# A change to a kernel

A Trainium2 kernel in raw Bass. Each change is traced through the code before it is run; then its result is given, and at the end why.

## The reference

~~~python
import numpy as np
import jax
import jax.numpy as jnp
def _softmax(x, axis=-1):
    return jax.nn.softmax(x, axis=axis)
def _gelu(x):
    return jax.nn.gelu(x, approximate=True)
def _silu(x):
    return jax.nn.silu(x)
def _sigmoid(x):
    return jax.nn.sigmoid(x)
def _layernorm(x, axis=-1, eps=1e-05):
    m = jnp.mean(x, axis=axis, keepdims=True)
    v = jnp.var(x, axis=axis, keepdims=True)
    return (x - m) / jnp.sqrt(v + eps)
def _scatter_add(tgt, idx, src, axis=0):
    return tgt.at[idx].add(src)
def _segment_sum(src, seg, n):
    return jax.ops.segment_sum(src, seg, n)
kernel_name = 'mk_gnn_ffn_d1_gnn_r8_6e35b1'
def setup_inputs(seed: int=0):
    np.random.seed(seed)
    _w = jnp.asarray
    def _rec_inputs():
        import jax
        import jax.numpy as jnp
        _gk = jax.random.key(seed)
        x = -0.0003019 + 1 * jax.random.normal(jax.random.fold_in(_gk, 1), (1250, 1024), jnp.float32)
        src = jax.random.randint(jax.random.fold_in(_gk, 2), (20000,), 0, 1250, jnp.int32)
        dst = jnp.minimum((1250 * jax.random.uniform(jax.random.fold_in(_gk, 3), (20000,)) ** 2.0).astype(jnp.int32), 9999)
        _o = jnp.argsort(dst, stable=True)
        src = src[_o]
        dst = dst[_o]
        return (x, src, dst)
    x, src, dst = _rec_inputs()
    def _L0_gnn_setup():
        import jax, jax.numpy as jnp
        import numpy as np
        N = 2500
        E = 40000
        D_IN = 1024
        D_OUT = 1024
        key = jax.random.key(seed)
        k1, k2, k3, k4 = jax.random.split(key, 4)
        x = jax.random.normal(k1, (N, D_IN), dtype=jnp.float32)
        edge_index = jax.random.randint(k2, (2, E), 0, N, dtype=jnp.int64)
        W = jax.random.normal(k3, (D_OUT, D_IN), dtype=jnp.float32) * (1.0 / np.sqrt(D_IN))
        b = jax.random.normal(k4, (D_OUT,), dtype=jnp.float32) * 0.01
        return {'x': x, 'edge_index': edge_index, 'W': W, 'b': b}
    _L0_gnn_all = _L0_gnn_setup()
    _L0_gnn_in = {k: v for k, v in _L0_gnn_all.items() if k in ('W', 'b')}
    del _L0_gnn_all
    def _L0_ffn_setup():
        import jax, jax.numpy as jnp
        import numpy as np
        EPS = 1e-05
        def _quantize(W):
            gamma = jnp.mean(jnp.abs(W))
            return jnp.clip(jnp.round(W / (gamma + EPS)), -1.0, 1.0)
        key = jax.random.key(seed)
        k_x, k_w1, k_b1, k_w2, k_b2 = jax.random.split(key, 5)
        n_embd = 1024
        d_ff = 4 * n_embd
        B, S = (4, 512)
        bound1 = 1.0 / np.sqrt(n_embd)
        bound2 = 1.0 / np.sqrt(d_ff)
        x = jax.random.normal(k_x, (B, S, n_embd), dtype=jnp.float32)
        W1 = jax.random.uniform(k_w1, (d_ff, n_embd), jnp.float32, -bound1, bound1)
        b1 = jax.random.uniform(k_b1, (d_ff,), jnp.float32, -bound1, bound1)
        W2 = jax.random.uniform(k_w2, (n_embd, d_ff), jnp.float32, -bound2, bound2)
        b2 = jax.random.uniform(k_b2, (n_embd,), jnp.float32, -bound2, bound2)
        return {'x': x, 'W1': W1, 'b1': b1, 'W2': W2, 'b2': b2}
    _L0_ffn_all = _L0_ffn_setup()
    _L0_ffn_in = {k: v for k, v in _L0_ffn_all.items() if k in ('W1', 'b1', 'W2', 'b2')}
    del _L0_ffn_all
    return {'x': x, 'src': src, 'dst': dst, 'L0_gnn_W': _L0_gnn_in['W'], 'L0_gnn_b': _L0_gnn_in['b'], 'L0_ffn_W1': _L0_ffn_in['W1'], 'L0_ffn_b1': _L0_ffn_in['b1'], 'L0_ffn_W2': _L0_ffn_in['W2'], 'L0_ffn_b2': _L0_ffn_in['b2']}
def reference(x, src, dst, L0_gnn_W, L0_gnn_b, L0_ffn_W1, L0_ffn_b1, L0_ffn_W2, L0_ffn_b2):
    import jax
    import jax.numpy as jnp
    def _L0_gnn_ref(x, edge_index, W, b):
        import jax, jax.numpy as jnp
        import numpy as np
        N = 2500
        E = 40000
        D_IN = 1024
        D_OUT = 1024
        num_nodes = x.shape[0]
        self_idx = jnp.arange(num_nodes, dtype=edge_index.dtype)
        ei = jnp.concatenate([edge_index, jnp.stack([self_idx, self_idx], axis=0)], axis=1)
        row, col = (ei[0], ei[1])
        h = jnp.einsum('nd,od->no', x, W) + b
        deg = jnp.zeros((num_nodes,), dtype=h.dtype).at[row].add(1.0)
        deg_inv_sqrt = deg ** (-0.5)
        norm = deg_inv_sqrt[row] * deg_inv_sqrt[col]
        msg = norm[:, None] * h[col]
        out = jax.ops.segment_sum(msg, row, num_segments=num_nodes)
        return out
    def _L0_ffn_ref(x, W1, b1, W2, b2):
        import jax, jax.numpy as jnp
        import numpy as np
        EPS = 1e-05
        def _quantize(W):
            gamma = jnp.mean(jnp.abs(W))
            return jnp.clip(jnp.round(W / (gamma + EPS)), -1.0, 1.0)
        Wq1 = _quantize(W1)
        Wq2 = _quantize(W2)
        h = jax.nn.relu(jnp.einsum('bsd,fd->bsf', x, Wq1) + b1)
        out = jnp.einsum('bsf,df->bsd', h, Wq2) + b2
        return out
    edge_index = jnp.stack([src, dst])
    x = x + _L0_gnn_ref(_layernorm(x, axis=-1), edge_index, L0_gnn_W, L0_gnn_b)
    x = x + _L0_ffn_ref(_layernorm(x, axis=-1)[None], L0_ffn_W1, L0_ffn_b1, L0_ffn_W2, L0_ffn_b2)[0]
    return x
_drawn_inputs = setup_inputs
def setup_inputs(seed=0):
    import zlib
    import numpy as np
    out = dict(_drawn_inputs(seed))
    spreads = {}
    factors = {'L0_gnn_b': 7.337, 'L0_ffn_b1': 64.0, 'L0_ffn_b2': 64.0}
    for name, (base, spread) in spreads.items():
        noise = np.random.default_rng([zlib.crc32(name.encode()), seed]).standard_normal(out[name].shape)
        drawn = base * np.exp(spread * noise) if base else spread * noise
        out[name] = jnp.asarray(drawn.astype(out[name].dtype))
    for name, factor in factors.items():
        out[name] = (out[name] * factor).astype(out[name].dtype)
    return out
~~~

## The kernel

This version passes the check below. Parts that the changes do not touch are left out, as marked.

~~~python
from contextlib import ExitStack
import concourse.bass as bass
from concourse import mybir
F32 = mybir.dt.float32
F16 = mybir.dt.float16
BF16 = mybir.dt.bfloat16
F8 = mybir.dt.float8e4
I32 = mybir.dt.int32
ALU = mybir.AluOpType
ACT = mybir.ActivationFunctionType
AX = mybir.AxisListType
P = 128
NODES = 1250
EDGES = 20000
D = 1024
F = 4096
TILE = 125
NT = NODES // TILE
ET = EDGES // TILE
GROUP = 4
EG = ET // GROUP
KD = D // P
KF = F // P
HALF = D // 2
# ... lines 25 to 28 left out
DIGIT = 256.0
DIGIT_MAX = 127
EXPONENT = 0x7F800000
ROUND = 12582912.0
THIRD = 417
# ... lines 34 to 39 left out
FIELD = 2 ** FIELD_BITS
SHIFT = NT * MAX_STEPS + 2 * NT
BLOCKS = ((0, 500), (500, 500), (1000, 250))
WCH = D
# ... lines 44 to 54 stand in the diff
A_DST = A_SRC + (SLOTS + 1) * SLOT_S
A_DIGITS = A_DST + SLOTS * SLOT_D + SLOTS % 2
B_H = 0
B_C = 2 * NT * D
B_CLO = B_C + NT * COLS
B_IOTA = B_CLO + NT * COLS // 2 + 1
# ... lines 61 to 65 left out
B_SIZE = B_HID + KF * 2 * BLOCKS[0][1]
TURN_BANK, H_BANK, C_BANK, SUM_BANK = 0, 2, 4, 7
AGG_BANKS = (4, 2)
UP_BANKS = (6, 7, 2, 3)
DOWN_BANKS = (4, 0)
def gnn_ffn(nc, x, src_t, dst_t, dst_g, wg_t, bg, w1_t, b1, w2_t, b2, out):
    ctx = ExitStack()
    with ctx:
        def sb(name, shape, dt):
            return ctx.enter_context(nc.sbuf_tensor(name, shape, dt))
        def sem(name):
            return ctx.enter_context(nc.semaphore(name))
        area_a = sb("area_a", [P, A_SIZE], F16)
        area_b = sb("area_b", [P, B_SIZE], F16)
        xt = sb("xt", [P, 2, D], F32)
        xn = sb("xn", [P, 2, D], F32)
        ev = sb("ev", [P, 2, D], F32)
        raw = sb("raw", [P, RAW, WCH], F32)
        brow = sb("brow", [P, D], F32)
        ident = sb("ident", [P, P], F32)
        ones = sb("ones", [P, P], F32)
# ... lines 87 to 95 stand in the diff
        wg_junk = area_a[:, A_WG:A_SIZE].bitcast(BF16)
        w1q = area_a[:, A_WG:A_SIZE].bitcast(F8).rearrange("p (k f) -> p k f", k=KD)
        wg_raw = area_b[:, 0:2 * KD * D].bitcast(F32).rearrange("p (k n) -> p k n", k=KD)
        h = area_b[:, B_H:B_C].rearrange("p (s j n) -> p s j n", s=2, j=NT)
        ct = area_b[:, B_C:B_CLO].rearrange("p (j n) -> p j n", j=NT)
        ct_lo = area_b[:, B_CLO:B_CLO + NT * COLS // 2].bitcast(F8).rearrange("p (j n) -> p j n", j=NT)
# ... lines 102 to 104 left out
        digits = area_a[:, A_DIGITS:A_DIGITS + 8 * SLOT_S].bitcast(F32).rearrange(
            "p (u s n) -> p u s n", u=2, s=2)[:, :, :, 0:THIRD]
        spare = area_a[:, A_WG - 2 * WCH:A_WG].bitcast(F32)
        one_self = one_src[:, SLOTS, :]
        iota = area_b[:, B_IOTA:B_IOTA + THIRD]
        idx = area_b[:, B_IDX:B_IOTA_DST].bitcast(F32).rearrange("p (a c) -> p a c", a=4)
        src_col, src_third, src_value = idx[:, 0, :], idx[:, 1, :], idx[:, 2, :]
# ... lines 112 to 123 stand in the diff
        b_run = B_REST + P + 4 * NCH
        run = area_b[:, b_run:b_run + 8 * (NT + 1)].bitcast(F32).rearrange("p (a s t) -> p a s t", a=2, s=2)
# ... lines 126 to 132 stand in the diff
        entry = sb("entry", [P, NT + 1], F32)
        def col(a, n=1):
            return small[:, a:a + n]
        edge_max, edge_min = col(0), col(1)
        rel_a, rel_b = col(2, NT), col(12, NT)
        votes, voted = col(22, 2 * NT), col(42, 2 * NT)
        deg, dinv = col(62, NT), col(72, NT)
        h_scale, out_scale = rel_a, rel_b
        peak, peak_all = col(82), col(83)
        deg_max = col(1)
# ... lines 143 to 158 left out
        edges_in, bg_in, b1_in, b2_in = sem("edges_in"), sem("bg_in"), sem("b1_in"), sem("b2_in")
        wg_in = [sem(f"wg_in{s}") for s in range(WG_LOADS)]
        x_in = [sem("x_in0"), sem("x_in1")]
        raw_in = [sem(f"raw_in{r}") for r in range(RAW + 3)]
        iota_done, pcol_done, votes_in, votes_done = sem("iota_done"), sem("pcol_done"), sem("votes_in"), sem("votes_done")
# ... lines 164 to 170 stand in the diff
            sem("deg_done"), sem("deg_root"), sem("peak_in"), sem("peak_done"), sem("degrees_done"))
        var_done, std_done, xn_done = sem("var_done"), sem("std_done"), sem("xn_done")
        turned, turned_hi, ln_done = sem("turned"), sem("turned_hi"), sem("ln_done")
        hot = [[sem(f"hot{s}{v}") for v in range(2)] for s in range(2)]
        hot_free = [[sem(f"hot_free{s}{v}") for v in range(2)] for s in range(2)]
        self_done, self_used = sem("self_done"), sem("self_used")
        c_done, c_hi, c_out = sem("c_done"), sem("c_hi"), sem("c_out")
        c_split, c_low = sem("c_split"), sem("c_low")
        h_done, h_out, h_hi, h_ready = sem("h_done"), sem("h_out"), sem("h_hi"), sem("h_ready")
        h_scaled, wg_scaled = sem("h_scaled"), sem("wg_scaled")
        agg_done, x1_done, x1b_done = sem("agg_done"), sem("x1_done"), sem("x1b_done")
        x1b_stored = [sem("x1b_stored0"), sem("x1b_stored1")]
        w_summed, w_sum_in, w_sum, thr_done = sem("w_summed"), sem("w_sum_in"), sem("w_sum"), sem("thr_done")
        w_sign, w_quant = sem("w_sign"), sem("w_quant")
        up_done, hid_hi = sem("up_done"), sem("hid_hi")
        up_free, relu_free = sem("up_free"), sem("relu_free")
        down_done, res_in, out_done = (
            sem("down_done"), [sem("res_in0"), sem("res_in1")], sem("out_done"))
        stored = [sem("stored0"), sem("stored1")]
        dve_step, parted, masked, moved = sem("dve_step"), sem("parted"), sem("masked"), sem("moved")
# ... lines 191 to 210 left out
        SUMS = [7] * 6 + [6] * 3 + [4]
# ... lines 212 to 245 left out
        def store_out(sp, i):
            sp.wait_ge(out_done, i + 3)
            sp.dma_start(out[i * TILE:(i + 1) * TILE, :], ev[0:TILE, i % 2, :]).then_inc(stored[i % 2], 16)
        @block.sync
        def _(sp):
            sent = [0]
            def load_chunk():
                n = sent[0]
                if slot_last[n] is not None:
                    kind, last = order[slot_last[n]]
                    sp.wait_ge(w_summed if kind == "sum" else w_quant, last + 1)
                elif slot_of[n] > RAW:
                    sp.wait_ge(x1b_stored[slot_of[n] - RAW - 1], 16 * NT // 2)
                sp.dma_start(stages[slot_of[n]], chunk_src(order[n][1])).then_inc(raw_in[slot_of[n]], 16)
                sent[0] += 1
            def load_x(k):
                t = k % NT
                if 2 <= k < NT + 2:
                    sp.wait_ge(xn_done, k - 1)
                elif k >= NT + 2:
                    sp.wait_ge(x1_done, k - NT - 1)
                sp.dma_start(xt[0:TILE, k % 2, :], x[t * TILE:(t + 1) * TILE, :]).then_inc(x_in[k % 2], 16)
            sp.dma_start(idx_i[0:TILE, 0:ET], src_t).then_inc(edges_in, 16)
            sp.dma_start(idx_i[0:TILE, ET:2 * ET], dst_t).then_inc(edges_in, 16)
            sp.dma_start(idx_g[0:EG, :], dst_g).then_inc(edges_in, 16)
            for s in range(WG_LOADS):
                if s == 2:
                    load_x(0)
                sp.dma_start(wg_raw[:, s * WG_K:(s + 1) * WG_K, :],
                             wg_t[s * WG_K * P:(s + 1) * WG_K * P, :].rearrange("(k p) n -> p k n", p=P)
                             ).then_inc(wg_in[s], 16)
# ... lines 277 to 289 stand in the diff
            for i in range(NT):
                if 1 <= i < NT - 1:
                    load_x(NT + i + 1)
                for _ in range(QUANTS[i]):
                    load_chunk()
            for _ in range(2 * NCH - EARLY):
                load_chunk()
            for s in range(2):
                sp.wait_ge(x1b_stored[s], 16 * NT // 2)
            for i in range(NT):
                if i < 2:
                    sp.wait_ge(x1_done, NT)
                else:
                    sp.wait_ge(out_done, i + 1)
                sp.dma_start(xt[0:TILE, i % 2, :], x1b[i * TILE:(i + 1) * TILE, :]).then_inc(res_in[i % 2], 16)
# ... lines 305 to 308 left out
            for s in range(2):
                sp.wait_ge(stored[s], 16 * NT // 2)
        @block.gpsimd
        def _(pool):
            nc.gpsimd.iota(tile_start[:, :], pattern=[[TILE, NT]], base=0, channel_multiplier=0,
                           allow_small_or_imprecise_dtypes=True).then_inc(pcol_done, 1)
            nc.gpsimd.iota(pcol[:, :], pattern=[[1, 1]], base=0, channel_multiplier=1,
                           allow_small_or_imprecise_dtypes=True).then_inc(pcol_done, 1)
            nc.gpsimd.iota(iota[:, :], pattern=[[1, THIRD]], base=0, channel_multiplier=0,
# ... lines 318 to 324 stand in the diff
            pool.wait_ge(peak_in, 1)
            nc.gpsimd.partition_all_reduce(peak_all, peak, P, bass.bass_isa.ReduceOp.max).then_inc(peak_done, 1)
            for k in range(KD):
                pool.wait_ge(wg_hi_done, k + 1)
                nc.gpsimd.tensor_tensor(wg[:, 1, k, :], wg_raw[:, k, :], wg[:, 0, k, :],
                                        ALU.subtract).then_inc(wg_done, 1)
            def ln_low(k):
                pool.wait_ge(turned_hi, k + 1)
                nc.gpsimd.tensor_tensor(
                    norm(k, 1), xn[:, k % 2, 0:KD * TILE].rearrange("p (b n) -> p b n", b=KD),
                    norm(k, 0), ALU.subtract).then_inc(ln_done, 1)
            def h_parts(t):
                pool.wait_ge(h_scaled, t + 1)
                nc.gpsimd.tensor_copy(h[0:TILE, 0, t, :], ev[0:TILE, t % 2, :]).then_inc(h_hi, 1)
                pool.wait_ge(h_hi, t + 1)
                nc.gpsimd.tensor_tensor(h[0:TILE, 1, t, :], ev[0:TILE, t % 2, :], h[0:TILE, 0, t, :],
                                        ALU.subtract).then_inc(h_ready, 1)
            ln_low(0)
# ... lines 343 to 349 stand in the diff
                    nc.gpsimd.tensor_tensor(digits[0:TILE, t % 2, 1, :], digits[0:TILE, t % 2, 1, :],
# ... lines 351 to 356 stand in the diff
                if i == NT - 1:
                    ln_low(NT + i - 1)
                pool.wait_ge(xn_done, NT + i + 1)
                nc.gpsimd.tensor_tensor(ev[0:TILE, i % 2, :], ev[0:TILE, i % 2, :], brow[0:TILE, :],
                                        ALU.add).then_inc(x1b_done, 1)
                pool.wait_ge(x1b_done, i + 1)
                pool.dma_start(x1b[i * TILE:(i + 1) * TILE, :], ev[0:TILE, i % 2, :]).then_inc(x1b_stored[i % 2], 16)
# ... lines 364 to 367 left out
        def _(act):
# ... lines 369 to 372 left out
            def ln_hi(k):
                act.wait_ge(turned, k + 1)
                turned_ps = ps[:, TURN_BANK:TURN_BANK + 2, 0:4 * TILE]
                nc.scalar.activation(xn[:, k % 2, 0:KD * TILE].rearrange("p (a n) -> p a n", a=2), turned_ps, ACT.Copy)
                if k == NT:
                    act.wait_ge(h_done, NT)
                nc.scalar.activation(norm(k, 0).rearrange("p (a b) n -> p a b n", a=2),
                                     turned_ps.rearrange("p a (b n) -> p a b n", b=4),
                                     ACT.Copy).then_inc(turned_hi, 1)
            act.wait_ge(eps_set, 1)
# ... lines 383 to 392 left out
            nc.scalar.activation(wg_junk[:, KD * D + KF:KD * D + KF + D], brow[:, :], ACT.Square,
                                 accum_out=part[:, 3:4]).then_inc(squares_done, 1)
            act.wait_ge(sumsq_done, 1)
            nc.scalar.activation(root, sumsq, ACT.Sqrt).then_inc(root_done, 1)
            ln_std(0)
# ... lines 398 to 404 stand in the diff
                nc.scalar.activation(wg_raw[:, k, :], wg_raw[:, k, :], ACT.Copy, scale=s_w).then_inc(wg_scaled, 1)
                act.wait_ge(wg_scaled, 2 * k + 2)
                act.sem_inc(wg_hi_done, 1)
            ln_hi(0)
            ln_std(1)
            def sum_chunks(first, number):
                for n in range(first, first + number):
                    chunk = wait_chunk(act, "sum", n)
                    nc.scalar.activation(chunk, chunk, ACT.Abs,
                                         accum_out=wabs[:, n // NCH, n % NCH:n % NCH + 1]).then_inc(w_summed, 1)
            def h_scale_up(t):
                act.wait_ge(h_out, t + 1)
                nc.scalar.activation(ev[0:TILE, t % 2, :], ev[0:TILE, t % 2, :], ACT.Copy,
                                     scale=h_scale[0:TILE, t:t + 1]).then_inc(h_scaled, 1)
            act.wait_ge(hot_used, DEG_CHUNKS)
            act.wait_ge(degrees_done, 1)
            largest = load_peak(act)
            n = 0
            for t in range(NT):
                if t >= 1:
# ... lines 425 to 432 stand in the diff
                                         scale=1.0 / DIGIT)
                    act.wait_ge(c_low, t + 1)
                    nc.scalar.activation(ct[0:TILE, t, 0:THIRD], digits[0:TILE, t % 2, 1, :], ACT.Copy,
                                         scale=DIGIT).then_inc(c_hi, 1)
                with act.If(largest > DIGIT_MAX):
                    act.wait_ge(c_done, t + 1)
                    for r in range(THIRDS):
# ... lines 440 to 446 stand in the diff
                w = m // NCH
                if m == 0:
                    act.wait_ge(thr_done, 1)
                    act.wait_ge(h_done, NT)
# ... lines 451 to 471 left out
            for b, (first, number) in enumerate(BLOCKS):
                if b:
                    act.wait_ge(down_done, first // TILE)
                if b == 0:
                    for f in range(KF):
# ... lines 477 to 481 left out
                        if f == 0 or f == 2:
                            act.wait_ge(ln_done, 2 * NT - 1 + f // 2)
# ... lines 484 to 489 left out
        def _(dve):
            steps, parts = [0], [0]
            def settle(ins):
                steps[0] += 1
                ins.then_inc(dve_step, 1)
                dve.wait_ge(dve_step, steps[0])
            nc.vector.memset(small[:, :], 0.0)
            nc.vector.memset(ones[:, :], 1.0)
            nc.vector.memset(eps[:, :], EPS * LNS ** -2).then_inc(eps_set, 1)
            dve.wait_ge(eps_set, 1)
# ... lines 500 to 513 left out
            nc.vector.tensor_scalar(votes[0:EG, NT:2 * NT], rel_a[0:EG, :], peak[0:EG, :], None,
                                    ALU.mult).then_inc(votes_in, 1)
# ... lines 516 to 519 left out
            def ln_stats(k):
# ... lines 521 to 526 left out
                for b in range(2):
                    last = nc.vector.bn_stats(stats[0:TILE, s, 6 * b:6 * b + 6], rows[:, b * HALF:(b + 1) * HALF])
                settle(last)
                nc.vector.bn_aggr(mean_var[0:TILE, s, :], stats[0:TILE, s, :]).then_inc(var_done, 1)
            def ln_apply(k):
# ... lines 532 to 534 left out
                if k >= 2:
                    dve.wait_ge(ln_done, k - 1)
                rows = xt[0:TILE, s, :] if k < NT else ev[0:TILE, s, :]
                nc.vector.tensor_scalar(xn[0:TILE, s, :], rows, mean_var[0:TILE, s, 0:1], rstd[0:TILE, s:s + 1],
                                        ALU.subtract, ALU.mult).then_inc(xn_done, 1)
            dve.wait_ge(iota_done, 2)
# ... lines 541 to 567 stand in the diff
            settle(nc.vector.tensor_tensor(last_group, last_group, first_group, ALU.subtract))
            steps_all = last_group
            settle(nc.vector.tensor_scalar(steps_all, last_group, 0.5, 0.25, ALU.mult, ALU.add))
            settle(nc.vector.tensor_scalar(steps_all, steps_all, 2.0, ROUND, ALU.max, ALU.add))
            settle(nc.vector.tensor_scalar(steps_all, steps_all, -ROUND, None, ALU.add))
            settle(nc.vector.tensor_scalar(rel_a, steps_all, -2.0, float(EG), ALU.mult, ALU.add))
# ... lines 574 to 580 left out
            while shift <= NT:
                nc.vector.tensor_copy(run[:, 1 - a, :, 0:shift], run[:, a, :, 0:shift])
                settle(nc.vector.tensor_tensor(run[:, 1 - a, :, shift:NT + 1], run[:, a, :, shift:NT + 1],
                                               run[:, a, :, 0:NT + 1 - shift], ALU.add))
                a, shift = 1 - a, 2 * shift
            settle(nc.vector.tensor_scalar(first_group, first_group, float(SHIFT), None, ALU.add))
            nc.vector.memset(entry[:, NT:NT + 1], 0.0)
            settle(nc.vector.scalar_tensor_tensor(entry[:, 0:NT], run[:, a, 0, 0:NT], -2.0, first_group,
                                                  ALU.mult, ALU.add))
# ... lines 590 to 595 stand in the diff
            nc.vector.tensor_copy(sumsq[:, 0:2], ps[:, H_BANK + 1, 0:2])
            nc.vector.tensor_copy(sumsq[:, 2:3], part[:, 3:4]).then_inc(sumsq_done, 1)
            dve.wait_ge(root_done, 1)
            settle(nc.vector.scalar_tensor_tensor(root[:, 2:3], root[:, 0:1], D ** 0.5, root[:, 2:3],
                                                  ALU.mult, ALU.add))
# ... lines 601 to 603 left out
            settle(nc.vector.tensor_scalar(bound.bitcast(I32), bound.bitcast(I32), EXPONENT, None,
                                           ALU.bitwise_and))
            settle(nc.vector.reciprocal(back, bound))
            nc.vector.tensor_scalar(scal[:, 0:3], back, TOP, None, ALU.mult)
            nc.vector.tensor_scalar(scal[:, 3:6], bound, 1.0 / TOP, None, ALU.mult)
            nc.vector.tensor_scalar(s_psum_h, bound[:, 0:1], 1.0 / (TOP * LNS), None, ALU.mult)
# ... lines 610 to 631 stand in the diff
            dve.wait_ge(peak_done, 1)
            nc.vector.tensor_copy(small_i[:, NT + 1:NT + 2], peak_all).then_inc(degrees_done, 1)
            def weight_sum(w):
                dve.wait_ge(w_summed, NCH * (w + 1))
                nc.vector.tensor_reduce(part[:, w:w + 1], wabs[:, w, :], AX.X, ALU.add).then_inc(w_sum_in, 1)
            def threshold(w):
# ... lines 638 to 640 left out
                nc.vector.tensor_scalar(thr[:, w:w + 1], thr[:, w:w + 1], 0.5, None, ALU.mult).then_inc(thr_done, 1)
            def h_leave(t):
                dve.wait_ge(h_done, t + 1)
# ... lines 644 to 647 left out
                for b in range(2):
                    last = nc.vector.scalar_tensor_tensor(
                        ev[0:TILE, t % 2, b * HALF:(b + 1) * HALF], ps[0:TILE, H_BANK + b, :], s_psum_h[0:TILE, :],
                        brow[0:TILE, b * HALF:(b + 1) * HALF], ALU.mult, ALU.add)
                last.then_inc(h_out, 1)
            def one_hots(base, start, end, s, waited):
                with dve.Fori(start, end) as step:
                    for v in range(2):
# ... lines 656 to 661 left out
                        for g in range(GROUP):
                            slot = (2 * s + v) * GROUP + g
                            last = nc.vector.tensor_scalar(one_src[0:TILE, slot, :], iota[0:TILE, :],
# ... lines 665 to 667 left out
                        last.then_inc(hot[s][v], 1)
            def self_hot(n):
                if n:
                    dve.wait_ge(self_used, n)
                nc.vector.tensor_scalar(one_self[0:TILE, :], iota[0:TILE, :], src_col[0:TILE, ET + t:ET + t + 1],
                                        src_value[0:TILE, ET + t:ET + t + 1],
                                        ALU.is_equal, ALU.mult).then_inc(self_done, 1)
            dve.wait_ge(degrees_done, 1)
            largest = load_peak(dve)
            for t in range(NT):
# ... lines 678 to 680 left out
                nc.vector.tensor_scalar(dst_rel[0:TILE, :], dst_16[0:TILE, :], -float(t * TILE), None,
                                        ALU.add).then_inc(moved, 1)
# ... lines 683 to 687 left out
                with dve.If(largest > DIGIT_MAX):
                    for r in range(THIRDS):
# ... lines 690 to 692 left out
                        nc.vector.tensor_scalar(src_value[0:TILE, :], src_third[0:TILE, :], float(r), None,
                                                ALU.is_equal).then_inc(masked, 1)
# ... lines 695 to 711 left out
                with dve.If(largest <= DIGIT_MAX):
# ... lines 713 to 719 left out
                    nc.vector.tensor_scalar(ct[0:TILE, t, THIRD:2 * THIRD], rest, ROUND, -ROUND,
                                            ALU.add, ALU.add).then_inc(c_split, 1)
# ... lines 722 to 729 left out
                if t + 1 < NT:
# ... lines 731 to 733 left out
                    base = bases(dve, following, before, end)
# ... lines 735 to 739 left out
            def quantise(m):
                w, chunk = m // NCH, stages[slot_of[place["quant", m]]]
# ... lines 742 to 745 left out
            for i in range(NT):
# ... lines 747 to 752 left out
                for b in range(2):
                    last = nc.vector.scalar_tensor_tensor(
                        ev[0:TILE, i % 2, b * HALF:(b + 1) * HALF], ps[0:TILE, AGG_BANKS[i % 2] + b, :],
                        out_scale[0:TILE, i:i + 1], xt[0:TILE, i % 2, b * HALF:(b + 1) * HALF], ALU.mult, ALU.add)
                last.then_inc(x1_done, 1)
# ... lines 758 to 765 left out
            def hid_low(before, f, u, number):
                dve.wait_ge(hid_hi, before + 1)
                nc.vector.tensor_tensor(hid[:, bass.ds(f, 1), 1, 0:number], relu_tile(u, number),
                                        hid[:, bass.ds(f, 1), 0, 0:number], ALU.subtract).then_inc(relu_free, 1)
            for b, (first, number) in enumerate(BLOCKS):
# ... lines 771 to 783 left out
                for i in range(first // TILE, (first + number) // TILE):
# ... lines 785 to 790 left out
                    for c in range(2):
                        last = nc.vector.scalar_tensor_tensor(
                            ev[0:TILE, i % 2, c * HALF:(c + 1) * HALF], ps[0:TILE, DOWN_BANKS[i % 2] + c, :],
                            i_hid[0:TILE, :], xt[0:TILE, i % 2, c * HALF:(c + 1) * HALF], ALU.mult, ALU.add)
                    last.then_inc(out_done, 1)
        @block.tensor
        def _(pe):
            for s in range(2):
                for v in range(2):
                    pe.sem_inc(hot_free[s][v], 1)
            pe.sem_inc(up_free, 4)
            pe.sem_inc(relu_free, 4)
# ... lines 803 to 816 stand in the diff
            def turn(k):
                pe.wait_ge(xn_done, k + 1)
                if k >= 1:
                    pe.wait_ge(turned_hi, k)
                for b in range(KD):
                    last = nc.tensor.transpose(ps[:, TURN_BANK + b // 4, (b % 4) * TILE:(b % 4 + 1) * TILE],
                                               xn[0:TILE, k % 2, b * P:(b + 1) * P], ident[0:TILE, 0:TILE])
# ... lines 824 to 842 stand in the diff
            largest = load_peak(pe)
            def self_counts(n, bank):
                pe.wait_ge(self_done, n + 1)
                nc.tensor.matmul(ps[0:TILE, bank, 0:THIRD], ident16[0:TILE, 0:TILE], one_self[0:TILE, :],
                                 start=True, stop=False, skip_group_check=True).then_inc(self_used, 1)
            def edge_counts(start, end, s, waited, bank):
                with pe.Fori(start, end) as step:
                    for v in range(2):
                        pe.wait_ge(hot[s][v], waited + step + 1)
                        for g in range(GROUP):
                            slot = (2 * s + v) * GROUP + g
                            last = nc.tensor.matmul(ps[0:TILE, bank, 0:THIRD], one_dst[0:TILE, 2 * s + v, :, g],
                                                    one_src[0:TILE, slot, :], start=False, stop=False,
                                                    skip_group_check=True)
                        last.then_inc(hot_free[s][v], 1)
            for t in range(NT):
                with pe.If(largest <= DIGIT_MAX):
                    if t >= 3:
                        pe.wait_ge(c_out, t - 2)
# ... lines 862 to 867 stand in the diff
                        pe.wait_ge(c_out, t)
                    for r in range(THIRDS):
# ... lines 870 to 878 stand in the diff
                    first_product(t)
                if t + 1 < NT:
                    before, end = end, load_tile(pe, t + 2)[1]
# ... lines 882 to 886 left out
            def aggregate(i, counts, j, start, stop):
                for s in range(2):
                    for c in range(2):
                        last = nc.tensor.matmul(ps[0:TILE, AGG_BANKS[i % 2] + c, :],
# ... lines 891 to 897 left out
            def aggregate_tiles(i, tiles):
                for j in tiles:
                    last = aggregate(i, ct, j, j == 0, j == NT - 1)
# ... lines 901 to 906 left out
                    if j == NT - 1:
                        last.then_inc(agg_done, 1)
# ... lines 909 to 911 left out
            pe.wait_ge(h_out, NT)
# ... lines 913 to 924 left out
            for b, (first, number) in enumerate(BLOCKS):
                if b == 0:
                    pe.wait_ge(ln_done, NT + number // TILE)
                if b == 1:
                    pe.wait_ge(ln_done, 2 * NT)
                for f in range(KF):
# ... lines 931 to 935 left out
                    if b == 0 and f % (WCH // P) == 0:
                        pe.wait_ge(w_quant, KD * (f * P // WCH + 1))
                    for k in range(KD):
                        for s in range(2):
                            last = nc.tensor.matmul(ps[:, UP_BANKS[f % 4], 0:number], w1q[:, k, f * P:(f + 1) * P],
                                                    ln_t[:, s, k, first:first + number],
                                                    start=(k == 0 and s == 0), stop=(k == KD - 1 and s == 1))
                    last.then_inc(up_done, 1)
# ... lines 944 to 946 left out
                for i in tiles:
# ... lines 948 to 950 left out
                    for f in range(KF):
# ... lines 952 to 955 left out
                        for s in range(2):
                            for c in range(2):
                                last = nc.tensor.matmul(ps[0:TILE, DOWN_BANKS[i % 2] + c, :],
# ... lines 959 to 962 left out
                    last.then_inc(down_done, 1)
# ... lines 964 to 988 left out
~~~

## The check

Each version is built for the chip and then run in the instruction-level simulator with its race detector on. The run must end, and the outputs must be finite and agree with the reference within bounds. A version can fail by a data race, a semaphore race, a deadlock, NaN or inf, wrong values, a read of memory that it has not written, or a refusal by the build. The simulator fills memory that was never written with NaN and refuses most reads of bytes that still belong to an earlier tile.

## Change 1, to the kernel above

~~~diff
--- before.py
+++ after.py
@@ -44,11 +44,13 @@
 NCH = D * F // (P * WCH)
 WG_LOADS = 4
 WG_K = KD // WG_LOADS
-WG_BEFORE = 3
+AMID, AFTER = range(2), range(2, KD)
+WG_BEFORE = 6
 RAW = 3
-DEG_TILES = 16
+LOW = 32
+HIGH = -(-NODES // LOW)
+DEG_TILES = 32
 DEG_CHUNKS = ET // DEG_TILES
-DEG_RING = 6
 A_WG = 2 * KD * NODES
 A_SIZE = A_WG + 2 * KD * D
 A_SRC = 4 * KD * TILE
@@ -87,9 +89,11 @@
         pcol = sb("pcol", [P, 1], F32)
         b1s = sb("b1s", [P, KF], F32)
         small = sb("small", [P, 96], F32)
+        deg_rows = sb("deg_rows", [HIGH, LOW], F32)
         small_i = sb("small_i", [P, NT + 2], I32)
         ps = ctx.enter_context(nc.psum_tensor("ps", [P, 8, 512], F32))
         x1b = nc.dram_tensor("x1b", (NODES, D), F32).ap()
+        degrees = nc.dram_tensor("degrees", (HIGH * LOW, 1), F32).ap()
         ln_t = area_a[:, 0:A_WG].rearrange("p (s k n) -> p s k n", s=2, k=KD)
         ln_r = area_a[:, 0:A_SRC].rearrange("p (u s k n) -> p u s k n", u=2, s=2, k=KD)
         wg = area_a[:, A_WG:A_SIZE].rearrange("p (s k n) -> p s k n", s=2, k=KD)
@@ -112,12 +116,14 @@
         dst_16 = idx[:, 3, 0:ET // 2].bitcast(F16)
         dst_rel = idx[:, 3, ET // 2:ET].bitcast(F16)
         iota_dst = area_b[:, B_IOTA_DST:B_REST].rearrange("p (n g) -> p n g", g=GROUP)
-        hot_size = DEG_TILES * TILE
-        hot_lo = area_b[:, B_C:B_C + DEG_RING * hot_size].rearrange("p (r n c) -> p r n c", r=DEG_RING, c=DEG_TILES)
-        b_rep = B_C + DEG_RING * hot_size
-        iota_rep = area_b[:, b_rep:b_rep + hot_size].rearrange("p (n c) -> p n c", c=DEG_TILES)
-        hot_hi = area_b[:, b_rep + hot_size:b_rep + hot_size + ET * NT].rearrange("p (c n) -> p c n", c=ET)
-        src_lo = area_b[:, b_rep + hot_size + ET * NT:b_rep + hot_size + ET * NT + ET]
+        b_hi = B_C + DEG_CHUNKS * LOW * DEG_TILES
+        b_rep = b_hi + DEG_CHUNKS * HIGH * DEG_TILES
+        b_src = b_rep + HIGH * DEG_TILES
+        hot_lo = area_b[:, B_C:b_hi].rearrange("p (r n c) -> p r n c", r=DEG_CHUNKS, c=DEG_TILES)
+        hot_hi = area_b[:, b_hi:b_rep].rearrange("p (r n c) -> p r n c", r=DEG_CHUNKS, c=DEG_TILES)
+        iota_rep = area_b[:, b_rep:b_src].rearrange("p (n c) -> p n c", c=DEG_TILES)
+        src_lo = area_b[:, b_src:b_src + ET]
+        src_hi = area_b[:, b_src + ET:b_src + 2 * ET]
         ident16 = area_b[:, B_REST:B_REST + P]
         wabs = area_b[:, B_REST + P:B_REST + P + 4 * NCH].bitcast(F32).rearrange(
             "p (w m) -> p w m", w=2)
@@ -126,7 +132,6 @@
         tile_start = area_b[:, b_run + 8 * (NT + 1):b_run + 8 * (NT + 1) + 2 * NT].bitcast(F32)
         idx_i = ev[:, 0, 0:2 * ET].bitcast(I32)
         idx_g = ev[:, 0, 2 * ET:2 * ET + EDGES // EG].bitcast(I32)
-        src_hi = ev[:, 1, 0:ET]
         src_f = ev[:, 1, ET:2 * ET + NT]
         w2q = area_b[:, B_W2:B_HID].bitcast(F8).rearrange("p (f n) -> p f n", f=KF)
         hid = area_b[:, B_HID:B_SIZE].rearrange("p (f s n) -> p f s n", f=KF, s=2)
@@ -164,7 +169,7 @@
         consts_done, table_done = sem("consts_done"), sem("table_done")
         squares_done, squares_in, squares_sum = sem("squares_done"), sem("squares_in"), sem("squares_sum")
         sumsq_done, root_done, scales_done = sem("sumsq_done"), sem("root_done"), sem("scales_done")
-        eps_set = sem("eps_set")
+        eps_set, deg_stored, deg_in = sem("eps_set"), sem("deg_stored"), sem("deg_in")
         wg_hi_done, wg_done = sem("wg_hi_done"), sem("wg_done")
         hot_done, hot_used = sem("hot_done"), sem("hot_used")
         deg_done, deg_root, peak_in, peak_done, degrees_done = (
@@ -277,13 +282,17 @@
             sp.dma_start(brow[:, :], bg.partition_broadcast(P)).then_inc(bg_in, 16)
             sp.dma_start(b1s[:, :], b1).then_inc(b1_in, 16)
             load_x(1)
+            sp.wait_ge(deg_done, 1)
+            sp.dma_start(degrees.rearrange("(p n) o -> p (n o)", n=LOW), deg_rows[:, :]).then_inc(deg_stored, 16)
+            sp.wait_ge(deg_stored, 16)
+            sp.dma_start(deg[0:TILE, :].unsqueeze(2), degrees[0:NODES, :].rearrange("(t p) o -> p t o", p=TILE),
+                         allow_slow_non_contiguous=True).then_inc(deg_in, 16)
             for t in range(NT):
-                if t + 2 < NT:
-                    load_x(t + 2)
-                if t == NT - 1:
-                    load_x(NT)
-                    load_x(NT + 1)
-                for _ in range(SUMS[t]):
+                if t == 0:
+                    load_x(2)
+                for n in range(SUMS[t]):
+                    if n == 3 and t < NT - 1:
+                        load_x(t + 3)
                     load_chunk()
             sp.wait_ge(h_out, NT)
             sp.dma_start(brow[:, :], b2.partition_broadcast(P)).then_inc(b2_in, 16)
@@ -318,7 +327,7 @@
                            allow_small_or_imprecise_dtypes=True).then_inc(iota_done, 1)
             nc.gpsimd.iota(iota_dst[:, :, :], pattern=[[1, TILE], [0, GROUP]], base=0, channel_multiplier=0,
                            allow_small_or_imprecise_dtypes=True)
-            nc.gpsimd.iota(iota_rep[:, :, :], pattern=[[1, TILE], [0, DEG_TILES]], base=0, channel_multiplier=0,
+            nc.gpsimd.iota(iota_rep[:, :, :], pattern=[[1, HIGH], [0, DEG_TILES]], base=0, channel_multiplier=0,
                            allow_small_or_imprecise_dtypes=True).then_inc(iota_done, 1)
             pool.wait_ge(votes_in, 1)
             nc.gpsimd.partition_all_reduce(voted, votes, P, bass.bass_isa.ReduceOp.max).then_inc(votes_done, 1)
@@ -343,7 +352,7 @@
             pool.wait_ge(degrees_done, 1)
             largest = load_peak(pool)
             for t in range(NT):
-                if t >= 1:
+                if 1 <= t < NT - 1:
                     h_parts(t - 1)
                 with pool.If(largest <= DIGIT_MAX):
                     pool.wait_ge(c_split, t + 1)
@@ -351,6 +360,7 @@
                                             ct[0:TILE, t, THIRD:2 * THIRD], ALU.subtract).then_inc(c_low, 1)
                 if t + 1 < NT:
                     ln_low(t + 1)
+            h_parts(NT - 2)
             h_parts(NT - 1)
             pool.wait_ge(b2_in, 16)
             for i in range(NT):
@@ -398,7 +408,7 @@
             act.wait_ge(scales_done, 1)
             for k in range(KD):
                 if k == WG_BEFORE:
-                    act.wait_ge(deg_done, 1)
+                    act.wait_ge(deg_in, 16)
                     nc.scalar.activation(dinv[0:TILE, :], deg[0:TILE, :], ACT.Sqrt).then_inc(deg_root, 1)
                 nc.scalar.activation(wg[:, 0, k, :], wg_raw[:, k, :], ACT.Copy, scale=s_w).then_inc(wg_scaled, 1)
                 act.wait_ge(wg_scaled, 2 * k + 1)
@@ -425,8 +435,10 @@
                     h_scale_up(t - 1)
                 if t + 2 < NT:
                     ln_std(t + 2)
+                sum_chunks(n, 2)
                 if t + 1 < NT:
                     ln_hi(t + 1)
+                sum_chunks(n + 2, 2)
                 with act.If(largest <= DIGIT_MAX):
                     act.wait_ge(c_split, t + 1)
                     nc.scalar.activation(ct[0:TILE, t, 2 * THIRD:COLS], digits[0:TILE, t % 2, 0, :], ACT.Copy,
@@ -440,7 +452,7 @@
                         last = nc.scalar.activation(ct[0:TILE, t, r * THIRD:(r + 1) * THIRD],
                                                     ps[0:TILE, C_BANK + r, 0:THIRD], ACT.Copy)
                     last.then_inc(c_hi, 1)
-                sum_chunks(n, SUMS[t])
+                sum_chunks(n + 4, SUMS[t] - 4)
                 n += SUMS[t]
             h_scale_up(NT - 1)
             def signs(m):
@@ -541,27 +553,32 @@
             nc.vector.tensor_scalar(ident[:, :], iota[:, 0:P], pcol[:, :], None, ALU.is_equal)
             nc.vector.tensor_scalar(ident16[:, :], iota[:, 0:P], pcol[:, :], None,
                                     ALU.is_equal).then_inc(consts_done, 1)
-            settle(nc.vector.tensor_scalar(src_hi[0:TILE, :], src_f[0:TILE, 0:ET], 1.0 / TILE, 0.5 / TILE - 0.5,
+            settle(nc.vector.tensor_scalar(src_hi[0:TILE, :], src_f[0:TILE, 0:ET], 1.0 / LOW, 0.5 / LOW - 0.5,
                                            ALU.mult, ALU.add))
             settle(nc.vector.tensor_scalar(src_hi[0:TILE, :], src_hi[0:TILE, :], ROUND, -ROUND, ALU.add, ALU.add))
-            settle(nc.vector.scalar_tensor_tensor(src_lo[0:TILE, :], src_hi[0:TILE, :], -float(TILE),
+            settle(nc.vector.scalar_tensor_tensor(src_lo[0:TILE, :], src_hi[0:TILE, :], -float(LOW),
                                                   src_f[0:TILE, 0:ET], ALU.mult, ALU.add))
-            nc.vector.tensor_tensor(hot_hi[0:TILE, :, :],
-                                    iota[0:TILE, 0:NT].unsqueeze(1).broadcast_to((TILE, ET, NT)),
-                                    src_hi[0:TILE, :].unsqueeze(2).broadcast_to((TILE, ET, NT)), ALU.is_equal)
             def degree_chunk(c):
-                if c >= DEG_RING:
-                    dve.wait_ge(hot_used, c - DEG_RING + 1)
-                nc.vector.tensor_tensor(
-                    hot_lo[0:TILE, c % DEG_RING, :, :], iota_rep[0:TILE, :, :],
-                    src_lo[0:TILE, c * DEG_TILES:(c + 1) * DEG_TILES].unsqueeze(1).broadcast_to((TILE, TILE, DEG_TILES)),
-                    ALU.is_equal).then_inc(hot_done, 1)
+                for hots, part_of in ((hot_lo, src_lo), (hot_hi, src_hi)):
+                    n = hots.shape[2]
+                    last = nc.vector.tensor_tensor(
+                        hots[0:TILE, c, :, :], iota_rep[0:TILE, 0:n, :],
+                        part_of[0:TILE, c * DEG_TILES:(c + 1) * DEG_TILES].unsqueeze(1).broadcast_to(
+                            (TILE, n, DEG_TILES)), ALU.is_equal)
+                last.then_inc(hot_done, 1)
             def square_sums():
                 dve.wait_ge(squares_done, WG_LOADS + 2)
                 nc.vector.tensor_copy(part[:, 1:2], part[:, 2:3])
                 nc.vector.tensor_reduce(part[:, 0:1], wg_sq[:, :], AX.X, ALU.add).then_inc(squares_in, 1)
             for c in range(DEG_CHUNKS):
                 degree_chunk(c)
+            dve.wait_ge(hot_used, DEG_CHUNKS)
+            nc.vector.tensor_scalar(deg_rows[0:HIGH, :], ps[0:HIGH, SUM_BANK, 0:LOW], 1.0, None,
+                                    ALU.add).then_inc(deg_done, 1)
+            dve.wait_ge(deg_done, 1)
+            nc.vector.memset(peak, 0.0)
+            settle(nc.vector.tensor_reduce(deg_max[0:HIGH, :], deg_rows[0:HIGH, :], AX.X, ALU.max))
+            nc.vector.tensor_copy(peak[0:HIGH, :], deg_max[0:HIGH, :]).then_inc(peak_in, 1)
             dve.wait_ge(votes_done, 1)
             last_group, first_group = voted[:, 0:NT], voted[:, NT:2 * NT]
             settle(nc.vector.tensor_scalar(first_group, first_group, -1.0, float(EG), ALU.mult, ALU.add))
@@ -590,6 +607,15 @@
             settle(nc.vector.scalar_tensor_tensor(entry[:, :], entry[:, :], float(FIELD), run[:, a, 0, :], ALU.mult, ALU.add))
             nc.vector.scalar_tensor_tensor(small_i[:, 0:NT + 1], entry[:, :], float(FIELD), run[:, a, 1, :],
                                            ALU.mult, ALU.add).then_inc(table_done, 1)
+            settle(nc.vector.tensor_scalar(src_third[0:TILE, :], src_f[0:TILE, :], float(THIRD), None, ALU.is_ge))
+            settle(nc.vector.tensor_scalar(src_col[0:TILE, :], src_f[0:TILE, :], 2.0 * THIRD, None, ALU.is_ge))
+            nc.vector.tensor_scalar(src_value[0:TILE, :], src_third[0:TILE, :], 1.0 - 1.0 / DIGIT, 1.0 / DIGIT,
+                                    ALU.mult, ALU.add)
+            settle(nc.vector.tensor_tensor(src_third[0:TILE, :], src_third[0:TILE, :], src_col[0:TILE, :], ALU.add))
+            settle(nc.vector.scalar_tensor_tensor(src_value[0:TILE, :], src_col[0:TILE, :], DIGIT - 1.0,
+                                                  src_value[0:TILE, :], ALU.mult, ALU.add))
+            settle(nc.vector.scalar_tensor_tensor(src_col[0:TILE, :], src_third[0:TILE, :], -float(THIRD),
+                                                  src_f[0:TILE, :], ALU.mult, ALU.add))
             square_sums()
             ln_stats(0)
             dve.wait_ge(squares_sum, 1)
@@ -610,22 +636,6 @@
             settle(nc.vector.tensor_scalar(s_psum_hid, back[:, 2:3], TOP / LNS, None, ALU.mult))
             nc.vector.tensor_scalar(b1s[:, :], b1s[:, :], s_hid, None, ALU.mult).then_inc(scales_done, 1)
             ln_apply(0)
-            settle(nc.vector.tensor_scalar(src_third[0:TILE, :], src_f[0:TILE, :], float(THIRD), None, ALU.is_ge))
-            settle(nc.vector.tensor_scalar(src_col[0:TILE, :], src_f[0:TILE, :], 2.0 * THIRD, None, ALU.is_ge))
-            nc.vector.tensor_scalar(src_value[0:TILE, :], src_third[0:TILE, :], 1.0 - 1.0 / DIGIT, 1.0 / DIGIT,
-                                    ALU.mult, ALU.add)
-            settle(nc.vector.tensor_tensor(src_third[0:TILE, :], src_third[0:TILE, :], src_col[0:TILE, :], ALU.add))
-            settle(nc.vector.scalar_tensor_tensor(src_value[0:TILE, :], src_col[0:TILE, :], DIGIT - 1.0,
-                                                  src_value[0:TILE, :], ALU.mult, ALU.add))
-            settle(nc.vector.scalar_tensor_tensor(src_col[0:TILE, :], src_third[0:TILE, :], -float(THIRD),
-                                                  src_f[0:TILE, :], ALU.mult, ALU.add))
-            dve.wait_ge(hot_used, DEG_CHUNKS)
-            settle(nc.vector.tensor_scalar(deg[0:TILE, :], ps[0:TILE, SUM_BANK, 0:NT], 1.0, None, ALU.add))
-            nc.vector.memset(peak, 0.0)
-            settle(nc.vector.tensor_reduce(deg_max[0:TILE, :], deg[0:TILE, :], AX.X, ALU.max))
-            nc.vector.tensor_copy(peak[0:TILE, :], deg_max[0:TILE, :]).then_inc(peak_in, 1)
-            dve.wait_ge(peak_in, 1)
-            dve.sem_inc(deg_done, 1)
             first_base, before = load_tile(dve, 0)[0], [0, 0]
             next_base, end = load_tile(dve, 1)
             base = bases(dve, first_base, before, end)
@@ -803,14 +813,14 @@
             pe.sem_inc(out_done, 2)
             pe.wait_ge(consts_done, 1)
             for c in range(ET):
-                chunk = c // DEG_TILES
-                if c % DEG_TILES == 0:
+                chunk, n = c // DEG_TILES, c % DEG_TILES
+                if n == 0:
                     pe.wait_ge(hot_done, chunk + 1)
-                last = nc.tensor.matmul(ps[0:TILE, SUM_BANK, 0:NT], hot_lo[0:TILE, chunk % DEG_RING, :, c % DEG_TILES],
-                                        hot_hi[0:TILE, c, :], start=(c == 0), stop=(c == ET - 1))
+                last = nc.tensor.matmul(ps[0:HIGH, SUM_BANK, 0:LOW], hot_hi[0:TILE, chunk, :, n],
+                                        hot_lo[0:TILE, chunk, :, n], start=(c == 0), stop=(c == ET - 1))
                 if c % DEG_TILES == DEG_TILES - 1:
                     last.then_inc(hot_used, 1)
-                if chunk == DEG_CHUNKS - 3 and c % DEG_TILES == DEG_TILES - 1:
+                if c == ET - 1:
                     pe.wait_ge(squares_in, 1)
                     nc.tensor.matmul(ps[:, H_BANK + 1, 0:2], ones[:, :], part[:, 0:2], start=True,
                                      stop=True).then_inc(squares_sum, 1)
@@ -824,19 +834,22 @@
                 last.then_inc(turned, 1)
             turn(0)
             pe.wait_ge(table_done, 1)
-            def first_product(t):
-                pe.wait_ge(ln_done, t + 1)
-                if t >= 1:
-                    pe.wait_ge(h_out, t)
-                for k in range(KD):
+            def first_product(t, ks=range(KD)):
+                if ks[0] == 0:
+                    pe.wait_ge(ln_done, t + 1)
+                    if t >= 1:
+                        pe.wait_ge(h_out, t)
+                for k in ks:
                     if t == 0:
                         pe.wait_ge(wg_done, k + 1)
                     for s, v in ((0, 0), (0, 1), (1, 0)):
                         for c in range(2):
                             last = nc.tensor.matmul(ps[0:TILE, H_BANK + c, :], ln_r[:, t % 2, s, k, :],
                                                     wg[:, v, k, c * HALF:(c + 1) * HALF],
-                                                    start=(k == 0 and s == 0 and v == 0), stop=(k == KD - 1 and s == 1))
-                last.then_inc(h_done, 1)
+                                                    start=(k == 0 and s == 0 and v == 0),
+                                                    stop=(k == KD - 1 and s == 1))
+                if ks[-1] == KD - 1:
+                    last.then_inc(h_done, 1)
             before = [0, 0]
             _, end = load_tile(pe, 1)
             pe.wait_ge(degrees_done, 1)
@@ -862,6 +875,8 @@
                     self_counts(t, C_BANK + t % 3)
                     for s in range(2):
                         edge_counts(before[s], end[s], s, 0, C_BANK + t % 3)
+                        if t == s == 0:
+                            first_product(0, AMID)
                 with pe.If(largest > DIGIT_MAX):
                     if t >= 1:
                         pe.wait_ge(c_hi, t)
@@ -870,9 +885,11 @@
                         self_counts(THIRDS * t + r, C_BANK + r)
                         for s in range(2):
                             edge_counts(before[s], end[s], s, passes_before(before[s], end[s], r), C_BANK + r)
+                    if t == 0:
+                        first_product(0, AMID)
                 pe.drain().then_inc(c_done, 1)
                 if t == 0:
-                    first_product(0)
+                    first_product(0, AFTER)
                 if t + 1 < NT:
                     turn(t + 1)
                 if t:
~~~

### Trace

**Step 1, the hunks in order.**
- Constants: `WG_BEFORE` 3→6, `LOW`=32, `HIGH`=40, `DEG_TILES`=32, `DEG_CHUNKS`=5, `DEG_RING` removed, `AMID`/`AFTER` new.
- New `deg_rows` [40, 32] F32 and DRAM `degrees` (1280, 1).
- `hot_lo`, `hot_hi`, `iota_rep`, `src_lo`, `src_hi` are laid out anew in `area_b`; `src_hi` leaves `ev[:, 1, 0:ET]`.
- Semaphores `deg_stored`, `deg_in` are new.
- sync: degrees go through DRAM into `deg`; `load_x` calls move between chunks.
- gpsimd: `iota_rep` counts to `HIGH`; `h_parts(8)` moves after the loop.
- scalar: waits `deg_in`; `sum_chunks` is split 2, 2, rest.
- vector: node ids are split by 32; `deg_rows`, `peak` and the `src_third` block come earlier.
- tensor: degree matmul becomes [40, 32] in `SUM_BANK`; the squares matmul follows the last tile; `first_product` is split.

**Step 2, the layout.** `B_C` = 20480. `hot_lo` takes 5·32·32 = 5120, so `b_hi` = 25600. `hot_hi` takes 5·40·32 = 6400, so `b_rep` = 32000. `iota_rep` takes 1280, so `b_src` = 33280, and `src_hi` ends at 33600. With `COLS` at 3·417 = 1251, `B_IOTA` is 39246, so `iota` is untouched. `wg_raw` ends at 16384, below `B_C`. The old layout reached 36240, so no growth arises. Later `ct` and `ct_lo` writes land here after the vector engine's own `dve.wait_ge(hot_used, DEG_CHUNKS)`, which covers the tensor reads.

**Step 3, degree matmul.** Stationary `hot_hi[0:TILE, chunk, :, n]` is [125, 40], moving `hot_lo` is [125, 32], output [40, 32] in one bank. Tile 0 waits `hot_done` 1, tile 64 waits 3, tile 128 waits 5. Each chunk has its own slots, so dropping the ring wait loses nothing. `hot_done` rides on the second in-order vector op. Tile 159 increments `hot_used` to 5 before `pe.wait_ge(squares_in, 1)`, so the earlier wait on the vector queue is met and no cycle forms.

**Step 4, who supplies the node split?** `src_hi` is now a slice of `area_b`, which is `F16`; before it was a slice of `ev`, `F32`. The first write is `src_f * 1/32 + (0.5/32 - 0.5)`. For node 32h+l this is h + (l+0.5)/32 − 0.5, that is, between h − 31/64 and h + 31/64. The engine computes in fp32, but the result is stored in fp16 before the second instruction adds `ROUND`. Does fp16 keep 31/64? Its significand has 11 bits: below 32 the spacing is 1/64 or finer, exact. From 32 to 64 the spacing is 1/32, and 31/64 falls midway between two values.

Node 1056 (h=33, l=0): 1056/32 − 0.484375 = 32.515625, which is 1040.5 units of 1/32. Ties to even give 1040, that is 32.5; truncation gives the same. The next line adds 12582912, where the fp32 spacing is 1: 12582944.5 goes to the even 12582944, so `src_hi` = 32. Then `src_lo` = 1056 − 1024 = 32.

`hot_lo` compares against `iota_rep[0:TILE, 0:n, :]` with n = 32, values 0 to 31. The value 32 matches none, so every edge from node 1056 is dropped from the count.

Other trips: node 1057 gives 32.546875 = 1041.5 units → 1042, rounds to 33, correct. Node 1087 (h=33, l=31) gives 33.484375 = 1071.5 units → 1072 = 33.5 → 34, so `src_lo` = −1, dropped. Node 1024 gives 31.515625, exact, → 32, correct. Node 1055 gives 32.5 → 32, correct. The same loss hits odd h: 1056, 1087, 1120, 1151, 1184, 1215 and 1248.

**Step 5, size of the effect.** Sources are uniform over 1250 with 20000 edges, about 16 per node. Those seven nodes read degree 1 instead of about 17, so `dinv` is 1 instead of about 0.24. The scale of their output rows is about four times too large, and so is their `h` where other nodes gather it. The layernorm and the ternary feed-forward then carry the altered row into all 1024 columns. The values stay finite. The edge counts in `ct` use `src_f`-derived `src_third` and `src_col`, not `src_hi`, so they stay right and nothing compensates.

**Step 6, the degree round trip.** `deg_rows` is written with `deg_done`; sync waits 1, stores, waits `deg_stored` 16 and loads `deg`. The Trainium skill's page on DMA requires exactly such a wait on the first DMA's semaphore. Row-major 32h+l matches `(t p)` with p = 125, and all 1280 entries are written. Scalar waits `deg_in` 16 before `Sqrt`. The initial `memset` of `small` precedes `deg_done` on the vector queue. Whether anyone still needs `edge_min`, the same column as `deg_max`, lies in left-out lines.

**Step 7, sync order against scalar.** At t=0: `load_x(2)` waits `xn_done` 1, chunks 0 to 2 go, `load_x(3)` waits `xn_done` 2, chunk 3 follows. Scalar needs chunk 3 only in `sum_chunks(n + 2, 2)`, after `ln_hi(1)`, which itself needs `turned` 2 and thus `xn_done` 2. At t=5, `load_x(8)` needs 7, as `ln_hi(6)` does. At t=8, `load_x(11)` needs 10, as `ln_hi(9)` does. At t=9, 4 chunks and no `load_x`. `SUMS` is at least 4, so the last part is never negative. No new cycle appears.

**Step 8, remaining moves.** `first_product(0, AMID)` does k 0 and 1 in banks 2 and 3 while counts use bank 4, so the accumulation groups are in separate banks. Its waits `ln_done` 1 and `wg_done` come from gpsimd work ahead of `degrees_done`. `AFTER` ends at k=7 and increments `h_done` once. Both branches run `AMID` exactly once. The vector read of bank 3 follows `squares_sum`, before these writes through the `scales_done` chain. `peak_in` now comes before `votes_done` is awaited, but gpsimd serves votes first without needing it. `h_parts(8)` then `h_parts(9)` keep the counts `h_scaled` 9, 10. The moved `src_third` block reads `src_f` in `ev` slot 1 before `h_leave(1)` overwrites it.

**Step 9, weighing.** The orderings in the printed lines hold, and every operand found is legal. The fp16 storage of `src_hi` before rounding miscounts seven nodes on every schedule, unless none of them has edges, which 20000 draws make implausible. The forecast is a completed run with finite, wrong rows; the remaining doubt is how loose the bounds are.

Verdict before the run: it gives wrong values (chance of passing: 8 in 100).

### Result

The version gave wrong values.

~~~text
output 0 (1250, 1024): relative error 5.507e-02 (under 2e-2 is asked for); farthest at (1056, 1005): 1506.4771728515625 for -1482.013671875
~~~

## Trying a fix

Step 4 names it: the message's farthest row, 1056, is the first of its seven miscounted nodes, and the wrong degree brings the 5.507e-02. The unrounded quotient needs an fp32 home; `ev[0:TILE, 1, 0:ET]`, the old place of `src_hi`, supplies it, while the rounded `src_hi` can stay fp16.

~~~diff
--- before.py
+++ after.py
@@ -554,7 +554,7 @@
             nc.vector.tensor_scalar(ident16[:, :], iota[:, 0:P], pcol[:, :], None,
                                     ALU.is_equal).then_inc(consts_done, 1)
-            settle(nc.vector.tensor_scalar(src_hi[0:TILE, :], src_f[0:TILE, 0:ET], 1.0 / LOW, 0.5 / LOW - 0.5,
+            settle(nc.vector.tensor_scalar(ev[0:TILE, 1, 0:ET], src_f[0:TILE, 0:ET], 1.0 / LOW, 0.5 / LOW - 0.5,
                                            ALU.mult, ALU.add))
-            settle(nc.vector.tensor_scalar(src_hi[0:TILE, :], src_hi[0:TILE, :], ROUND, -ROUND, ALU.add, ALU.add))
+            settle(nc.vector.tensor_scalar(src_hi[0:TILE, :], ev[0:TILE, 1, 0:ET], ROUND, -ROUND, ALU.add, ALU.add))
             settle(nc.vector.scalar_tensor_tensor(src_lo[0:TILE, :], src_hi[0:TILE, :], -float(LOW),
                                                   src_f[0:TILE, 0:ET], ALU.mult, ALU.add))
~~~

In fp32 the quotient stays within 31/64 of the right integer, so the `ROUND` pair yields 0 to 39, all exact in fp16, and `src_lo` stays in 0 to 31. The scratch held the old `src_hi` at the same point and lies beside `src_f`, so no new space or semaphore is needed. The remaining risk is a smaller error that the miscounted degrees hid, which seems unlikely. Chance of passing: 93 in 100.

The patched version passed the check.

The run confirms the cure: with the quotient held in fp32 the outputs agree within the bounds, though the patched version was not run on a chip. Nothing of the change is given up; `src_hi` keeps its place in `area_b`, and only the scratch returns to `ev`. That no left-out line uses that scratch meanwhile was inferred from its former use. The print shows no second place with the slip.

## Why change 1 failed

The deciding rule is arithmetic on the code's dtypes: an instruction's result is rounded to its output's dtype before the next instruction reads it, so the quotient was rounded twice. Before the change `src_hi` lay in `ev`, which is `F32`, and the split by 125 kept the quotient below 10, where even a store rounded to the nearest fp16 would have left every node right. The fault needs both the split by 32, which takes the quotient past 32, and the `F16` buffer.

A chip would be harmed too: the Trainium skill's page on VectorE gives fp32 compute, but the store is still fp16. Not run there.

The trace in hindsight. The forecast was right. Step 4 decided it: the stored fp16 value, the tie and the seven nodes recount correctly.

Step 8 is too narrow in one branch: "counts use bank 4". With `largest > DIGIT_MAX` they use `C_BANK + r`, starting at 4 and going on upward. Its conclusion stands, since `first_product` writes banks 2 and 3.

Step 6 left `edge_min`, which shares a column with `deg_max`, to left-out lines. The patched version passed with the round trip, the early `peak` and the split of `first_product` all kept, so the run found no fault in them together; none was tested alone. The trace named no second fault, and none showed.

To carry over. When a change moves an intermediate to another buffer, check that buffer's dtype against each value stored there, unrounded fractions included. Work the largest ids and both ends of a rounding interval by hand.
